# A change to a kernel

A Trainium2 kernel in raw Bass. Each change is traced through the code before it is run; then its result is given, and at the end why.

## The inputs

From the reference program:

~~~python
kernel_name = 'mk_decoder_postln_d1_seqx_r4_9bbc1a'
~~~

The reference program's inputs, by name, type and shape:

~~~text
x: float32 [8, 256, 512]
ctx_512: float32 [8, 256, 128]
L0_attn_Wq: float32 [512, 512]
L0_attn_Wk: float32 [512, 128]
L0_attn_Wv: float32 [512, 128]
L0_attn_Wo: float32 [512, 512]
L0_xattn_Wq: float32 [512, 512]
L0_xattn_Wkv_expand: float32 [1024, 128]
L0_xattn_Wout: float32 [512, 512]
L0_ffn_amp_w: float32 [512, 512]
L0_ffn_amp_b: float32 [512]
L0_ffn_ph_w: float32 [512, 512]
L0_ffn_ph_b: float32 [512]
L0_ffn_ent_w: float32 [2, 512, 2048]
L0_ffn_ent_b: float32 [2, 2048]
L0_ffn_ent_pw: float32 [2, 2048, 512]
L0_ffn_ent_pb: float32 [2, 512]
L0_ffn_path_w: float32 [2, 2, 512, 512]
L0_ffn_path_b: float32 [2, 2, 512]
L0_ffn_phase: float32 [2, 2, 512]
L0_ffn_ln3_g: float32 [2, 512]
L0_ffn_ln3_b: float32 [2, 512]
L0_ffn_ln4_g: float32 [2, 512]
L0_ffn_ln4_b: float32 [2, 512]
~~~

## The kernel

This version passes the check below. Parts that the changes do not touch are left out, as marked.

~~~python
from contextlib import ExitStack
import concourse.bass as bass
from concourse import mybir
F32 = mybir.dt.float32
F32R = mybir.dt.float32r
BF16 = mybir.dt.bfloat16
ALU = mybir.AluOpType
ACT = mybir.ActivationFunctionType
AX = mybir.AxisListType
P = 128
B, S, D = 8, 256, 512
L = 128
NH, HD = 16, 32
NKV = 4
KT = D // P
TT = S // P
HG = P // HD
NG = NH // HG
EW = 4 * D
ET = EW // P
NL, NP = 2, 2
BT = 4
NB = B * S // (BT * P)
EPS = 1e-5
SCALE = HD ** -0.5
MASKED = -1e30
SQRT_HALF = 0.5 ** 0.5
PI = 3.141592653589793
MOD_LINKS = 8
KV = NKV * HD
OFF_K = 0
OFF_V = OFF_K + KT * KV
OFF_Q = OFF_V + KT * KV
OFF_CKV = OFF_Q + KT * D
OFF_WO = OFF_CKV + 2 * D
OFF_CQ = OFF_WO + KT * D
OFF_COUT = OFF_CQ + KT * D
W_ATT = OFF_COUT + KT * D
OFF_AMP, OFF_PH = 0, KT * D
OFF_ENT = [2 * KT * D, 4 * KT * D]
OFF_PATH = [3 * KT * D, 5 * KT * D]
W_FFN = 6 * KT * D
class Plan:
    def __init__(self, full, drained, s_hi=None):
        self.full, self.drained = full + [s_hi], drained + [None]
        self.base = [1] * len(self.full)
        self.count = [0] * len(self.full)
        self.per = [0] * len(self.full)
        self.at = {}
        self.ring = 0
    def after(self, it=0):
        p = Plan(self.full[:-1], self.drained[:-1], self.full[-1])
        p.base = [b + it * n + c for b, n, c in zip(self.base, self.per, self.count)]
        p.ring = self.ring
        return p
    def loop(self):
        self.per = list(self.count)
        return self
    def take(self, name, bank):
        self.count[bank] += 1
        self.at[name] = (bank, self.count[bank])
    def take_hi(self, name):
        self.take(("hi", name), len(self.full) - 1)
    def bank(self, name):
        return self.at[name][0]
    def value(self, it, name):
        bank, k = self.at[name]
        return it * self.per[bank] + (self.base[bank] + k)
    def begin(self, eng):
        for sem in self.full + self.drained:
            if sem is not None:
                eng.sem_inc(sem, 1)
class Banks:
    def __init__(self, eng, plan, it):
        self.eng, self.plan, self.it = eng, plan, it
    def wait_free(self, name):
        self.eng.wait_ge(self.plan.drained[self.plan.bank(name)], self.plan.value(self.it, name) - 1)
    def wait_full(self, name):
        self.eng.wait_ge(self.plan.full[self.plan.bank(name)], self.plan.value(self.it, name))
    def wait_hi(self, name):
        self.wait_full(("hi", name))
    def wait_drained(self, name):
        self.eng.wait_ge(self.plan.drained[self.plan.bank(name)], self.plan.value(self.it, name))
    def filled(self, name, ins):
        ins.then_inc(self.plan.full[self.plan.bank(name)], 1)
    def drain(self, name, ins):
        ins.then_inc(self.plan.drained[self.plan.bank(name)], 1)
def groups_of(cross, nxt):
    return (list(range(NG)) if cross else []) + (list(range(NG, 2 * NG)) if nxt else [])
def schedule(cross, nxt, proj):
    n = len(groups_of(cross, nxt))
    ev = []
    if cross:
        ev += [("ck", 0), ("ck", 1), ("wo", 0), ("wo", 1)]
    if nxt:
        ev += [("sv", 0), ("sv", 1)]
    if cross:
        ev += [("x1t", 0)]
    if nxt:
        ev += [("sq", 1)]
    if cross:
        ev += [("x1t", 1)]
    if nxt:
        ev += [("sq", 2)]
    if cross:
        ev += [("cq", 0), ("cq", 1)]
    for i in range(n + 2):
        ev.append(("step", i))
        if i == 0 and cross:
            ev += [("cq", 2), ("cq", 3), ("ck", 2), ("ck", 3)] + [("cv", t) for t in range(TT)]
        if i == 0 and nxt:
            ev.append(("sq", 3))
        if i == 0 and not cross:
            ev.append(("weights", 0))
        if i == 1 and not cross:
            ev.append(("weights", 1))
        if i == n - 2 and cross and nxt:
            ev.append(("wout", 0))
        if i == n - 1 and cross and nxt:
            ev.append(("wout", 1))
        if i == n and proj:
            ev.append(("sk", 0))
    if cross and not nxt:
        ev += [("wout", 0), ("wout", 1)]
    if proj:
        ev.append(("sq", 0))
    return ev
N_RING = 5
T_BANKS, O_BANK = (5, 6), 7
SPLIT = ("sk", "sq", "ck", "x1t", "cq")
def attention_plan(plan, cross, nxt, proj):
    def ring(name):
        plan.take(name, plan.ring % N_RING)
        plan.ring += 1
    n = len(groups_of(cross, nxt))
    for kind, i in schedule(cross, nxt, proj):
        if kind == "step":
            if i < n:
                for j in range(HG):
                    ring(("S", i, j))
            for js in ((0, 1), (2, 3)):
                if 1 <= i <= n:
                    for j in js:
                        plan.take(("T", i - 1, j), T_BANKS[j % 2])
                if i >= 2 and js[0] == 0:
                    plan.take(("O", i - 2), O_BANK)
        elif kind != "weights":
            ring((kind, i))
            if kind in SPLIT:
                plan.take_hi((kind, i))
    return plan
def wait_alone(eng, sem, value, s_passed):
    eng.wait_ge(sem, value)
    eng.sem_inc(s_passed, 1)
def split_products(t, out, lhs, rhs, kts, first=True, last=True):
    for n, k in enumerate(kts):
        for m, (a, b) in enumerate(((0, 0), (0, 1), (1, 0))):
            ins = t.matmul(out, lhs(a, k), rhs(b, k), start=first and n == 0 and m == 0,
                           stop=last and n == len(kts) - 1 and m == 2, skip_group_check=True)
    return ins
def build(nc, A):
    with ExitStack() as whole:
        def sem(name):
            return whole.enter_context(nc.semaphore(name))
        def sb(ctx, name, shape, dt=F32):
            return ctx.enter_context(nc.sbuf_tensor(name, shape, dt))
        banks = [whole.enter_context(nc.psum_tensor(f"bank{i}", [P, 512], F32)) for i in range(8)]
# ... lines 168 to 172 left out
        with ExitStack() as ctx:
            W = sb(ctx, "w_ffn", [P, 2, W_FFN], F32R)
# ... lines 175 to 180 left out
def attention_phase(nc, ctx, sb, sem, A, banks, x2, ident, s_const, s_passed):
    W = sb(ctx, "w_att", [P, 2, W_ATT], F32R)
    xT_raw = x2[:, (B - 1) * TT:, :].rearrange("p t (k s) -> p (t k) s", k=KT // TT)
    xT = sb(ctx, "xT", [P, 2, KT, S], F32R)
# ... lines 185 to 188 left out
    sv = sb(ctx, "sv", [P, TT, KV])
    cqT = sb(ctx, "cqT", [P, 2, NG, S], F32R)
    ckT = sb(ctx, "ckT", [P, 2, NG, S], F32R)
    cv = sb(ctx, "cv", [P, TT, D])
    PW = S // 2 + S
    RING = 2 * HG
# ... lines 195 to 210 left out
    ident16 = sb(ctx, "ident16", [P, P], BF16)
    mask16 = sb(ctx, "mask16", [P, 2, P], BF16)
    s_xT, s_ctx, s_x = sem("s_xT"), sem("s_ctx"), sem("s_x")
    s_x0 = sem("s_x0")
    s_xh, s_xs = sem("s_xh"), sem("s_xs")
# ... lines 216 to 226 left out
    PRO = [("sk", 0), ("sq", 0)]
# ... lines 228 to 231 left out
    FIRST, LOOP, SECOND_LAST, LAST = (0, 1, 1), (1, 1, 1), (1, 1, 0), (1, 0, 0)
# ... lines 233 to 241 left out
    def every_iteration(eng, body):
        body(-1, plan_first, *FIRST)
        with eng.Fori(0, B - 2) as b:
            body(b, plan_loop, *LOOP)
        body(B - 2, plan_6, *SECOND_LAST)
        body(B - 1, plan_7, *LAST)
    def group_number(b, groups, i):
        return b * (2 * NG) + (NG + groups[i] + 1)
    x2f = x2[:, :, :].rearrange("p t d -> p (t d)")
# ... lines 251 to 261 left out
    KEYS, QUERIES, VALUES = 1, 1 + KT, 2 + KT
    LOTS = [(0, KEYS), (KEYS, VALUES), (VALUES, VALUES + 6), (VALUES + 6, len(pieces))]
    with nc.Block() as block:
        @block.sync
        def _(q):
# ... lines 267 to 269 left out
            def load(what, b):
                dst, src, s_ = {"xT": (xT_raw[:, :, :], xT_of, s_xT), "ctx": (ctx_raw[:, :], ctx_of, s_ctx),
                                "x": (xres[:, :, :], x_of, s_x)}[what]
                q.dma_start(dst, src[b]).then_inc(s_, 16)
            def load_weights(n):
                _, dst, src = matrices[n]
                k = dst.shape[1] // src.shape[1]
                q.dma_start(dst.rearrange("p (k n) -> p k n", k=k), src.rearrange("(k p) n -> p k n", p=P)).then_inc(s_wraw[n], 16)
# ... lines 278 to 286 left out
            load("x", 0)
            def next_loads(b, last):
                wait_alone(q, s_cs, b + 1, s_passed)
                load("ctx", b + 1)
                if not last:
                    wait_alone(q, s_xs, b + 2, s_passed)
                    load("xT", b + 2)
                wait_alone(q, s_norm, b * (2 * TT) + 2 * TT, s_passed)
                load("x", b + 1)
            with q.Fori(0, B - 2) as b:
# ... lines 297 to 299 left out
        def _(g):
            plan_pro.begin(g)
            g.memset(ident[:, :], 0.0).then_inc(s_const, 1)
            g.memset(ident16[:, :], 0.0).then_inc(s_const, 1)
            g.memset(mask16[:, :, :], 0.0).then_inc(s_const, 1)
            g.memset(half[:, :], -0.5).then_inc(s_const, 1)
            g.wait_ge(s_const, 4)
            for m in (ident, ident16):
                g.affine_select(out=m[:, :], in_=m[:, :], compare_op=ALU.not_equal, fill=1.0, base=0,
                                pattern=[[-1, P]], channel_multiplier=1).then_inc(s_const, 1)
            g.affine_select(out=mask16[:, :, :], in_=mask16[:, :, :], compare_op=ALU.is_ge, fill=MASKED, base=0,
                            pattern=[[0, 2], [-1, P]], channel_multiplier=1).then_inc(s_const, 1)
            def split(hi, lo, raw, s_h, s_l, n):
                g.tensor_scalar(hi, raw, 1.0, 1.0, ALU.mult, ALU.mult).then_inc(s_h, 1)
                g.wait_ge(s_h, n)
                g.tensor_tensor(lo, raw, hi.bitcast(F32), ALU.subtract).then_inc(s_l, 1)
            def split_x(b):
                wait_alone(g, s_xT, b * 16 + 16, s_passed)
                split(xT[:, 0, :, :], xT[:, 1, :, :], xT_raw[:, :, :], s_xh, s_xs, b)
            def split_ctx(b):
                wait_alone(g, s_ctx, b * 16 + 16, s_passed)
                split(ctxT[:, 0, :], ctxT[:, 1, :], ctx_raw[:, :], s_ch, s_cs, b + 1)
            def body(b, plan, cross, nxt, proj):
                k = Banks(g, plan, b)
                groups = groups_of(cross, nxt)
                def copies(i):
                    n = group_number(b, groups, i)
                    wait_alone(g, s_rden, n, s_passed)
                    src = rden[:, i % 2, :, :].rearrange("p (j o) t -> p t j o", o=1).broadcast_to([P, TT, HG, HD])
                    g.tensor_scalar(rwide[:, i % 2, :, :].rearrange("p t (j d) -> p t j d", j=HG), src, 1.0, 1.0, ALU.mult, ALU.mult).then_inc(s_wide, 1)
                def split_output(i):
                    k.wait_drained(("O", i))
                    g.sem_inc(s_passed, 1)
                    oT = oT_cross if groups[i] < NG else oT_self
                    t = groups[i] % NG
                    split(oT[:, 0, t, :], oT[:, 1, t, :], o32[:, i % 2, :], s_oh, s_os, group_number(b, groups, i))
                def rstd_of(ai, i):
                    n = b * (2 * TT) + (ai * TT + i + 1)
                    wait_alone(g, s_agg, n, s_passed)
                    g.tensor_scalar(rstd[:, i, 0:1], mv[:, i, 1:2], EPS, None, ALU.add).then_inc(s_var, 1)
                    g.wait_ge(s_var, n)
                    g.tensor_tensor(rstd[:, i, 1:2], rstd[:, i, 0:1], half[:, :], ALU.pow).then_inc(s_rstd, 1)
                for kind, i in schedule(cross, nxt, proj):
                    if kind == "wo":
                        rstd_of(0, i)
                    elif kind == "wout":
                        rstd_of(1, i)
                    elif kind == "step":
                        if 1 <= i <= len(groups):
                            copies(i - 1)
                        if i >= 2:
                            split_output(i - 2)
                    elif (kind, i) == ("sq", KT - 1) and proj:
                        k.wait_full((kind, i))
                        split_x(b + 2)
                        if not cross:
                            split_ctx(0)
                    elif (kind, i) == ("cv", TT - 1) and nxt:
                        k.wait_full((kind, i))
                        split_ctx(b + 1)
            every_iteration(g, body)
        @block.scalar
        def _(s):
            def weights(lot):
                for n, off, raw in pieces[slice(*lot)]:
                    s.wait_ge(s_wraw[n], 16)
                    s.activation(W[:, 0, off:off + D], raw, ACT.Copy).then_inc(s_whi, 1)
            def hi(k, name, out, scale=1.0):
                k.wait_full(name)
                src = banks[k.plan.bank(name)][:, 0:512 if len(out.shape) == 3 else S]
                if len(out.shape) == 3:
                    src = src.rearrange("p (k s) -> p k s", k=KT)
                s.activation(out, src, ACT.Copy, scale=scale).then_inc(s_hi, 1)
            def values(k, name, out):
                k.wait_full(name)
                k.drain(name, s.activation(out, banks[k.plan.bank(name)][:, 0:out.shape[1]], ACT.Copy))
            def projection(k, kind, i):
                if kind == "sk":
                    hi(k, (kind, i), skT[:, 0, :])
                elif kind == "sq":
                    hi(k, (kind, i), sqT[:, 0, i, :], SCALE)
                elif kind == "ck":
                    hi(k, (kind, i), ckT[:, 0, i, :])
                elif kind == "cq":
                    hi(k, (kind, i), cqT[:, 0, i, :], SCALE)
                elif kind == "x1t":
                    hi(k, (kind, i), x1T[:, 0, :, i * P:(i + 1) * P])
                elif kind == "sv":
# ... lines 388 to 396 left out
            projection(k, "sq", 0)
            def body(b, plan, cross, nxt, proj):
                k = Banks(s, plan, b)
                groups = groups_of(cross, nxt)
                def step(i):
                    if 1 <= i <= len(groups):
                        k.wait_full(("T", i - 1, 0))
                        k.drain(("T", i - 1, 0), s.activation(probT[:, ((i - 1) % 2) * HG, :], banks[plan.bank(("T", i - 1, 0))][:, 0:PW], ACT.Copy))
                    if i >= len(groups):
                        return
                    for j in range(HG):
                        slot = (i % 2) * HG + j
                        s.wait_ge(s_max, b * (2 * NG * HG) + (NG + groups[i]) * HG + j + 1)
                        bank = banks[plan.bank(("S", i, j))]
                        s.activation(prob[:, slot, 0:P], bank[:, 0:P], ACT.Exp, bias=nmax[:, slot, 0:1], accum_out=den[:, i % 2, j, 0:1])
                        k.drain(("S", i, j), s.activation(prob[:, slot, P:PW], bank[:, P:PW], ACT.Exp, bias=nmax[:, slot, 1:2],
                                                          accum_out=den[:, i % 2, j, 1:2]))
                for kind, i in schedule(cross, nxt, proj):
                    if kind == "step":
                        step(i)
                    elif kind == "weights":
                        weights(LOTS[2 + i])
                    else:
                        projection(k, kind, i)
            every_iteration(s, body)
        @block.vector
        def _(v):
            def weights(lot):
                for i in range(*lot):
                    _, off, raw = pieces[i]
                    v.wait_ge(s_whi, i + 1)
                    v.tensor_tensor(W[:, 1, off:off + D], raw, W[:, 0, off:off + D].bitcast(F32), ALU.subtract).then_inc(s_wlo, 1)
            def lo(k, name, hi, out, scale=1.0):
                k.wait_hi(name)
                src = banks[k.plan.bank(name)][:, 0:512 if len(out.shape) == 3 else S]
                if len(out.shape) == 3:
                    src = src.rearrange("p (k s) -> p k s", k=KT)
                k.drain(name, v.scalar_tensor_tensor(out, src, scale, hi.bitcast(F32), ALU.mult, ALU.subtract))
            def projection(k, kind, i):
                if kind == "sk":
                    lo(k, (kind, i), skT[:, 0, :], skT[:, 1, :])
                elif kind == "sq":
                    lo(k, (kind, i), sqT[:, 0, i, :], sqT[:, 1, i, :], SCALE)
                elif kind == "ck":
                    lo(k, (kind, i), ckT[:, 0, i, :], ckT[:, 1, i, :])
                elif kind == "cq":
                    lo(k, (kind, i), cqT[:, 0, i, :], cqT[:, 1, i, :], SCALE)
                elif kind == "x1t":
                    lo(k, (kind, i), x1T[:, 0, :, i * P:(i + 1) * P], x1T[:, 1, :, i * P:(i + 1) * P])
            v.wait_ge(s_x0, 1)
            v.tensor_tensor(xT[:, 1, :, :], xT_raw[:, :, :], xT[:, 0, :, :].bitcast(F32), ALU.subtract).then_inc(s_xs, 1)
            weights(LOTS[0])
            k = Banks(v, plan_pro, 0)
            weights(LOTS[1])
            projection(k, "sk", 0)
            projection(k, "sq", 0)
            def body(b, plan, cross, nxt, proj):
                k = Banks(v, plan, b)
                groups = groups_of(cross, nxt)
                def maxima(i, j):
                    slot = (i % 2) * HG + j
                    k.wait_full(("S", i, j))
                    bank = banks[plan.bank(("S", i, j))]
                    v.tensor_reduce(nmax[:, slot, 0:1], bank[:, 0:P], AX.X, ALU.max, negate=True)
                    v.tensor_reduce(nmax[:, slot, 1:2], bank[:, P:PW], AX.X, ALU.max, negate=True).then_inc(s_max, 1)
                def probT_tile(i, j):
                    k.wait_full(("T", i, j))
                    k.drain(("T", i, j), v.tensor_copy(probT[:, (i % 2) * HG + j, :], banks[plan.bank(("T", i, j))][:, 0:PW]))
                def reciprocals(i):
                    k.wait_drained(("S", i, HG - 1))
                    v.reciprocal(rden[:, i % 2, :, :], den[:, i % 2, :, :]).then_inc(s_rden, 1)
                def output(i):
                    n = group_number(b, groups, i)
                    k.wait_full(("O", i))
                    bank = banks[plan.bank(("O", i))]
                    v.tensor_copy(rT[:, i % 2, :], bank[:, S:2 * S]).then_inc(s_rT, 1)
                    v.wait_ge(s_rT, n)
                    if i >= 2:
                        v.wait_ge(s_os, n - 2)
                    k.drain(("O", i), v.tensor_tensor(o32[:, i % 2, :], bank[:, 0:S], rT[:, i % 2, :], ALU.mult))
                def step(i):
                    n = len(groups)
                    if i < n:
                        maxima(i, 0)
                    if 1 <= i <= n:
                        probT_tile(i - 1, 1)
                    if i < n:
                        for j in range(1, HG):
                            maxima(i, j)
                    if 1 <= i <= n:
                        reciprocals(i - 1)
                    if i >= 2:
                        output(i - 2)
                    if 1 <= i <= n:
                        probT_tile(i - 1, 2)
                        probT_tile(i - 1, 3)
                def add_and_measure(ai, i):
                    name, n = (("wo", "wout")[ai], i), b * (2 * TT) + (ai * TT + i + 1)
                    k.wait_full(name)
                    if ai == 0:
                        v.wait_ge(s_x, b * 16 + 16)
                    else:
                        v.wait_ge(s_norm, b * (2 * TT) + (i + 1))
                    k.drain(name, v.tensor_tensor(xres[:, i, :], banks[plan.bank(name)][:, :], xres[:, i, :], ALU.add))
                    k.wait_drained(name)
                    v.bn_stats(stats[:, i, :], xres[:, i, :]).then_inc(s_bn, 1)
                    wait_alone(v, s_bn, n, s_passed)
                    v.bn_aggr(mv[:, i, :], stats[:, i, :]).then_inc(s_agg, 1)
                def normalise(ai, i, out):
                    v.wait_ge(s_rstd, b * (2 * TT) + (ai * TT + i + 1))
                    v.tensor_scalar(out, xres[:, i, :], mv[:, i, 0:1], rstd[:, i, 1:2], ALU.subtract, ALU.mult).then_inc(s_norm, 1)
                ready = None
                for kind, i in schedule(cross, nxt, proj):
                    if kind == "step":
                        step(i)
                    elif kind == "weights":
                        weights(LOTS[2 + i])
                    elif kind == "wo":
                        add_and_measure(0, i)
                        normalise(0, i, xres[:, i, :])
# ... lines 517 to 525 left out
            every_iteration(v, body)
            v.wait_ge(s_norm, B * 2 * TT)
        @block.tensor
        def _(t):
            def feature_major(k, name, w, src, kts):
                k.wait_free(name)
                k.filled(name, split_products(t, banks[k.plan.bank(name)][:, 0:S], w, src, kts))
            def token_major(k, name, src, w, kts, width):
                k.wait_free(name)
                k.filled(name, split_products(t, banks[k.plan.bank(name)][:, 0:width], src, w, kts))
            def weight(off, h, row, first, n):
                return W[:, h, off + row * D + first:off + row * D + first + n]
            def projection(k, kind, i):
                name, tok = (kind, i), slice(i * P, (i + 1) * P)
                if kind == "sk":
                    feature_major(k, name, lambda h, c: W[:, h, OFF_K + c * KV:OFF_K + (c + 1) * KV], lambda h, c: xT[:, h, c, :], range(KT))
                elif kind == "sv":
                    token_major(k, name, lambda h, c: xT[:, h, c, tok], lambda h, c: W[:, h, OFF_V + c * KV:OFF_V + (c + 1) * KV], range(KT), KV)
                elif kind == "sq":
                    feature_major(k, name, lambda h, c: weight(OFF_Q, h, c, i * P, P), lambda h, c: xT[:, h, c, :], range(KT))
                elif kind == "ck":
                    feature_major(k, name, lambda h, c: weight(OFF_CKV, h, 0, i * P, P), lambda h, c: ctxT[:, h, :], [0])
                elif kind == "cv":
                    token_major(k, name, lambda h, c: ctxT[:, h, tok], lambda h, c: weight(OFF_CKV, h, 1, 0, D), [0], D)
                elif kind == "cq":
                    feature_major(k, name, lambda h, c: weight(OFF_CQ, h, c, i * P, P), lambda h, c: x1T[:, h, c, :], range(KT))
            k = Banks(t, plan_pro, 0)
            t.wait_ge(s_xs, 1)
            t.wait_ge(s_wlo, KEYS)
            projection(k, "sk", 0)
            t.wait_ge(s_wlo, QUERIES)
            projection(k, "sq", 0)
            t.wait_ge(s_wlo, VALUES)
            t.wait_ge(s_const, 7)
            def body(b, plan, cross, nxt, proj):
                k = Banks(t, plan, b)
                groups = groups_of(cross, nxt)
                def scores(i):
                    g = groups[i] % NG
                    qT, kT = (cqT, lambda h: ckT[:, h, g, :]) if groups[i] < NG else (sqT, lambda h: skT[:, h, :])
                    if groups[i] < NG:
                        k.wait_drained(("cq", g))
                        k.wait_drained(("ck", g))
                    elif g > 0:
                        k.wait_drained(("sq", g))
                    bank = [banks[plan.bank(("S", i, j))] for j in range(HG)]
                    for j in range(HG):
                        k.wait_free(("S", i, j))
                        diag = bank[j][:, :].rearrange("p (a b c) -> p a b c", a=2, b=2)[:, :, 0, :]
                        t.matmul(diag, ident16[:, :], mask16[:, :, :], start=True, stop=False, skip_group_check=True)
                    for qt in range(TT):
                        for m, (x, y) in enumerate(((0, 0), (0, 1), (1, 0))):
                            for j in range(HG):
                                rows = slice(HD * j, HD * (j + 1))
                                ins = t.matmul(bank[j][:, P * qt:P * qt + P * (qt + 1)], qT[rows, x, g, qt * P:(qt + 1) * P],
                                               kT(y)[rows, 0:P * (qt + 1)], start=False, stop=qt == TT - 1 and m == 2, skip_group_check=True)
                                if qt == TT - 1 and m == 2:
                                    k.filled(("S", i, j), ins)
                def transposes(i, j):
                    k.wait_drained(("S", i, j))
                    k.wait_free(("T", i, j))
                    bank = banks[plan.bank(("T", i, j))]
                    for c in range(3):
                        ins = t.transpose(bank[:, c * P:(c + 1) * P], prob[:, (i % 2) * HG + j, c * P:(c + 1) * P], ident[:, :])
                    k.filled(("T", i, j), ins)
                def outputs(i):
                    g = groups[i] % NG
                    k.wait_free(("O", i))
                    bank = banks[O_BANK]
                    for j in range(HG):
                        k.wait_drained(("T", i, j))
                    for kt in range(2):
                        for j in range(HG):
                            v_ = cv[:, kt, HD * (HG * g + j):HD * (HG * g + j + 1)] if groups[i] < NG else sv[:, kt, HD * j:HD * (j + 1)]
                            t.matmul(bank[HD * j:HD * (j + 1), kt * P:S], v_, probT[:, (i % 2) * HG + j, kt * S:S + kt * P],
                                     start=kt == 0, stop=kt == 1, skip_group_check=True)
                    t.wait_ge(s_wide, group_number(b, groups, i))
                    for qt in range(TT):
                        ins = t.transpose(bank[:, S + qt * P:S + (qt + 1) * P], rwide[:, i % 2, qt, :], ident[:, :])
                    k.filled(("O", i), ins)
                def project_out(ai, i):
                    name, off, oT = ((("wo", i), OFF_WO, oT_self), (("wout", i), OFF_COUT, oT_cross))[ai]
                    k.wait_free(name)
                    for c in range(KT):
                        if i == 0:
                            t.wait_ge(s_os, b * (2 * NG) + (ai * NG + c + 1))
                        ins = split_products(t, banks[plan.bank(name)][:, :], lambda h, c: oT[:, h, c, i * P:(i + 1) * P],
                                             lambda h, c: weight(off, h, c, 0, D), [c], first=c == 0, last=c == KT - 1)
                    k.filled(name, ins)
                for kind, i in schedule(cross, nxt, proj):
                    if kind == "step":
                        if i < len(groups):
                            scores(i)
                        if 1 <= i <= len(groups):
                            transposes(i - 1, 0)
                            transposes(i - 1, 1)
                        if i >= 2:
                            outputs(i - 2)
                        if 1 <= i <= len(groups):
                            transposes(i - 1, 2)
                            transposes(i - 1, 3)
                    elif kind == "wo":
                        project_out(0, i)
                    elif kind == "wout":
                        project_out(1, i)
                    elif kind == "x1t":
                        t.wait_ge(s_norm, b * (2 * TT) + (i + 1))
                        k.wait_free((kind, i))
                        for c in range(KT):
                            ins = t.transpose(banks[plan.bank((kind, i))][:, c * P:(c + 1) * P], xres[:, i, c * P:(c + 1) * P], ident[:, :])
                        k.filled((kind, i), ins)
                    elif kind != "weights":
# ... lines 638 to 642 left out
                        if (kind, i) == ("cq", 0):
                            for u in range(TT):
                                k.wait_drained(("x1t", u))
                        projection(k, kind, i)
            every_iteration(t, body)
def fusion_phase(nc, ctx, sb, sem, A, banks, W, bias, x2, xT, ident, s_passed):
    R, HR = 4, 2
# ... lines 650 to 656 left out
    NM = NP * KT
    mod = sb(ctx, "mod", [P, NL * NM])
    turns = sb(ctx, "turns", [P, NL * NM])
    diag = t32[:, :, :].rearrange("p z (c j) -> p (z c) j", j=P)
# ... lines 661 to 680 left out
    MOD_BANKS = (KT + 1, KT + 2)
    layers = W[:, :, 2 * KT * D:].rearrange("p h (l z c) -> p h l z c", l=NL, z=2)
    gates = W[:, :, 0:2 * KT * D].rearrange("p h (l c) -> p h l c", l=2)
    SUM_LINKS = 3 + 3 * KT
    AUX = 2 * KT
    FIN = 3 * KT
    AHEAD = {s_lo.name: R, s_prod.name: R, s_tile.name: 1, s_acc.name: 1, s_t32.name: 1}
    ahead = lambda s_: AHEAD[s_.name]
    def own(k):
        return slice(k * P, (k + 1) * P)
    with nc.Block() as block:
# ... lines 692 to 695 left out
                def load(kt):
                    wait_alone(q, s_lo, l * ET + (kt + 1 - R + ahead(s_lo)), s_passed)
                    wait_alone(q, s_prod, l * ET + (kt + 1 - R + ahead(s_prod)), s_passed)
                    q.dma_start(raw[:, kt % R, 0, :], A["ent_wT"][l, kt * P:(kt + 1) * P, :]).then_inc(s_raw[kt % R], 16)
                    q.dma_start(raw[:, kt % R, 1, :], A["ent_pw"][l, kt * P:(kt + 1) * P, :]).then_inc(s_raw[kt % R], 16)
                def load_aux(n):
                    if n < 2:
                        wait_alone(q, s_t32, l * KT + ahead(s_t32), s_passed)
                    elif n - 2 < KT:
                        wait_alone(q, s_wlo, l * (2 * KT) + (n - 1), s_passed)
                    else:
                        wait_alone(q, s_t32, l * KT + (n - 1 - KT + ahead(s_t32)), s_passed)
                    if n < KT:
                        q.dma_start(aux[:, n % 2, 0, :], A["gate_w"][l, n * P:(n + 1) * P, :]).then_inc(s_aux[n % 2], 16)
                    else:
                        k = n - KT
                        q.dma_start(aux[:, n % 2, :, :], A["path_w"][l, :, k * P:(k + 1) * P, :].rearrange("w p d -> p w d")).then_inc(s_aux[n % 2], 16)
# ... lines 713 to 746 left out
        def _(s):
# ... lines 748 to 753 left out
            with s.Fori(0, NL) as l:
                def finished(z, k):
                    if z:
                        s.wait_ge(s_t32, l * KT + (k + 1 + ahead(s_t32)))
                    else:
                        s.wait_ge(full[k], l + 2)
                    s.activation(layers[:, 0, l, z, k * D:(k + 1) * D], t32[:, k % 2, :] if z else banks[k][:, :], ACT.Copy).then_inc(s_whi, 1)
                for kt in range(ET):
                    s.wait_ge(s_raw[kt % R], l * (32 * ET // R) + 32 * (kt // R + 1))
# ... lines 763 to 777 left out
        def _(v):
            links = {}
            def link(ins, sem_, before=0):
                links[sem_.name] = links.get(sem_.name, 0) + 1
                ins.then_inc(sem_, 1)
                v.wait_ge(sem_, before + links[sem_.name])
            for i in range(BT):
# ... lines 785 to 787 left out
                if i == 0:
                    M = 1.5 * 2 ** 23
# ... lines 790 to 799 left out
            with v.Fori(0, NL) as l:
                def spread():
                    col = mod[:, :].rearrange("p (l c o) -> p l c o", l=NL, o=1)[:, l, :, :].broadcast_to([P, NM, P])
                    v.wait_ge(s_wlo, l * (2 * KT) + 1)
                    one = ident[:, :].rearrange("p (o j) -> p o j", o=1).broadcast_to([P, NM, P])
                    v.tensor_tensor(diag[:, :, :], one, col, ALU.mult).then_inc(s_diag, 1)
                def path_bias():
                    v.wait_ge(s_small, l * 32 + 32)
                    v.wait_ge(s_mfull, l + 1)
                    for w in range(NP):
                        link(v.tensor_tensor(pbias[:, w, :], pbias[:, w, :], banks[MOD_BANKS[w]][:, :], ALU.mult), s_sum, l * SUM_LINKS)
                    link(v.tensor_tensor(bias[:, 2 * l + 1, :], pbias[:, 0, :], pbias[:, 1, :], ALU.add), s_sum, l * SUM_LINKS)
                def lo_of_path(k):
                    v.wait_ge(s_whi, l * FIN + (KT + k + 1))
                    v.tensor_tensor(layers[:, 1, l, 1, k * D:(k + 1) * D], t32[:, k % 2, :],
                                    layers[:, 0, l, 1, k * D:(k + 1) * D].bitcast(F32), ALU.subtract).then_inc(s_wlo, 1)
                def path(k):
                    n = KT + k
                    v.wait_ge(s_aux[n % 2], l * (16 * AUX // 2) + 16 * (n // 2 + 1))
                    a = aux[:, n % 2, :, :]
                    for w in range(NP):
                        link(v.tensor_tensor(a[:, w, :], a[:, w, :], banks[MOD_BANKS[w]][:, :], ALU.mult), s_sum, l * SUM_LINKS)
                    link(v.tensor_tensor(a[:, 0, own(k)], a[:, 0, own(k)], ident[:, :], ALU.add), s_sum, l * SUM_LINKS)
                    if k >= 2:
                        v.wait_ge(s_wlo, l * (2 * KT) + (KT + k - 1))
                    v.tensor_tensor(t32[:, k % 2, :], a[:, 0, :], a[:, 1, :], ALU.add).then_inc(s_t32, 1)
                def gate_lo(n):
                    v.wait_ge(s_whi, l * FIN + (n + 1))
                    v.tensor_tensor(gates[:, 1, l, n * D:(n + 1) * D], aux[:, n % 2, 0, :],
                                    gates[:, 0, l, n * D:(n + 1) * D].bitcast(F32), ALU.subtract).then_inc(s_wlo, 1)
# ... lines 830 to 850 left out
        def _(t):
# ... lines 852 to 855 left out
            with t.Fori(0, NL) as l:
# ... lines 857 to 877 left out
                t.wait_ge(drained[KT], l + 1)
                t.matmul(banks[KT][:, :], ones[:, :], acc[:, :], start=True, stop=True).then_inc(full[KT], 1)
def ffn_order(last):
    UN = 2 * NL * BT
    order = [("mm", 0), ("mm", 1)]
    for u in range(2, UN + 2):
        if u < UN:
            order.append(("mm", u))
        if not last and u == 2:
            order += [("xt", i) for i in range(BT)]
        if u - 2 < UN - BT:
            order.append(("tr", u - 2))
    return order + ([] if last else [(w, m) for m in range(KT) for w in ("ph", "amp")])
def ffn_phase(nc, ctx, sb, sem, A, banks, W, bias, x2, xT, ident, s_passed):
    BS = BT * P
    UN = 2 * NL * BT
# ... lines 894 to 898 left out
    HT = 4
# ... lines 900 to 902 left out
    NCOL = 2 * KT + 2 * (2 * NL - 1) * KT
# ... lines 904 to 926 left out
    LN = UN + BT
    plan_pro = Plan(full, drained)
    def ring(plan, names):
        for name in names:
            plan.take(name, plan.ring % 8)
            plan.ring += 1
        return plan
# ... lines 934 to 937 left out
    def every_block(eng, body):
        with eng.Fori(0, NB - 1) as b:
            body(b, plan_body, False)
        body(NB - 1, plan_last, True)
    def gain(s, k):
        c = 2 * KT + 2 * KT * s + k
        return cols[:, c:c + 1]
    def shift(s, k):
        c = 2 * KT + 2 * KT * s + KT + k
        return cols[:, c:c + 1]
    with nc.Block() as block:
# ... lines 949 to 956 left out
            def body(b, plan, load):
                if load:
                    Banks(q, plan, b).wait_full(("xt", BT - 1))
                    q.sem_inc(s_passed, 1)
                    q.dma_start(xb[:, :, :], blocks[:, b + 2, :, :]).then_inc(s_xb, 16)
                for i in range(BT):
                    wait_alone(q, s_fin, b * BT + (i + 1), s_passed)
                    q.dma_start(out[b * BT + i], y[:, i, :]).then_inc(s_out, 16)
# ... lines 965 to 970 left out
        def _(g):
# ... lines 972 to 977 left out
            g.wait_ge(s_ln, 32)
            def body(b, plan, last):
                def rstd_of(n):
                    i = (n - 1) % BT
                    m = b * LN + n
                    wait_alone(g, s_agg, m, s_passed)
                    g.tensor_scalar(rstd[:, i, 0:1], mv[:, i, 1:2], EPS, None, ALU.add).then_inc(s_var, 1)
                    g.wait_ge(s_var, m)
                    g.tensor_tensor(rstd[:, i, 1:2], rstd[:, i, 0:1], nhalf[:, :], ALU.pow).then_inc(s_rstd, 1)
                def lo(u):
                    i = u % BT
                    g.wait_ge(s_hhi, b * (UN - BT) + (u + 1))
                    g.tensor_tensor(hT[:, 1, :, i * P:(i + 1) * P], ht[:, u % HT, :, :],
                                    hT[:, 0, :, i * P:(i + 1) * P].bitcast(F32), ALU.subtract).then_inc(s_hlo, 1)
                def residual(i):
                    x = x2[:, b * BT + i, :]
                    g.tensor_tensor(x, x, lnb[:, :], ALU.add).then_inc(s_res, 1)
                spare = (0, 1, UN - 2, UN - 1)
                for u in range(UN):
                    if 2 <= u < UN - BT + 2:
                        lo(u - 2)
                    rstd_of(u + 1)
                    if u in spare:
                        residual(spare.index(u))
                for i in range(BT):
                    rstd_of(UN + i + 1)
            every_block(g, body)
        @block.scalar
        def _(s):
            s.wait_ge(s_c, 4)
            s.wait_ge(s_cols, 16)
            def x2T_hi(k, i):
                k.wait_full(("xt", i))
                bank = banks[k.plan.bank(("xt", i))][:, :].rearrange("p (k s) -> p k s", k=KT)
                s.activation(xT[:, 0, :, i * P:(i + 1) * P], bank, ACT.Copy).then_inc(s_hi, 1)
# ... lines 1013 to 1027 left out
            gates(Banks(s, plan_pro, 0), 0)
            def body(b, plan, last):
                k = Banks(s, plan, b)
                def hT_of(u):
                    k.wait_full(("tr", u))
                    if u >= HT:
                        s.wait_ge(s_hlo, b * (UN - BT) + (u - HT + 1))
                    bank = banks[plan.bank(("tr", u))]
                    for c in range(KT):
                        ins = s.activation(ht[:, u % HT, c, :], bank[:, c * P:(c + 1) * P], ACT.Identity,
                                           bias=shift(u // BT, c), scale=gain(u // BT, c))
                    k.drain(("tr", u), ins)
                    k.wait_drained(("tr", u))
                    i = u % BT
                    s.activation(hT[:, 0, :, i * P:(i + 1) * P], ht[:, u % HT, :, :], ACT.Copy).then_inc(s_hhi, 1)
                for kind, n in ffn_order(last):
                    if kind == "tr":
                        hT_of(n)
                    elif kind == "xt":
                        x2T_hi(k, n)
                if not last:
                    gates(k, b + 1)
            every_block(s, body)
        @block.vector
        def _(v):
            v.wait_ge(s_cols, 16)
            v.tensor_scalar(half_ampb[:, :], cols[:, 0:KT], 0.5, None, ALU.mult).then_inc(s_c, 1)
            def x2T_lo(k, i, n):
                v.wait_ge(s_hi, n)
                bank = banks[k.plan.bank(("xt", i))][:, :].rearrange("p (k s) -> p k s", k=KT)
                k.drain(("xt", i), v.tensor_tensor(xT[:, 1, :, i * P:(i + 1) * P], bank, xT[:, 0, :, i * P:(i + 1) * P].bitcast(F32), ALU.subtract))
            def h0(k, block, m):
                n = block * KT + (m + 1)
                k.wait_drained(("amp", m))
                v.wait_ge(s_sin, n)
                v.scalar_tensor_tensor(wave[:, m % 2, :], amp[:, m % 2, :], 1.0, wave[:, m % 2, :], ALU.add, ALU.mult).then_inc(s_h0, 1)
                v.wait_ge(s_h0hi, n)
                v.scalar_tensor_tensor(hT[:, 1, m, :], wave[:, m % 2, :], SQRT_HALF, hT[:, 0, m, :].bitcast(F32), ALU.mult, ALU.subtract).then_inc(s_h0lo, 1)
            k = Banks(v, plan_pro, 0)
            for m in range(KT):
                h0(k, 0, m)
            def body(b, plan, last):
                k = Banks(v, plan, b)
                def statistics(i, n):
                    v.bn_stats(stats[:, i, :], y[:, i, :]).then_inc(s_bn, 1)
                    wait_alone(v, s_bn, b * LN + n, s_passed)
                    v.bn_aggr(mv[:, i, :], stats[:, i, :]).then_inc(s_agg, 1)
                def normalise(i, n, s_done):
                    v.wait_ge(s_rstd, b * LN + n)
                    v.tensor_scalar(y[:, i, :], y[:, i, :], mv[:, i, 0:1], rstd[:, i, 1:2], ALU.subtract, ALU.mult).then_inc(s_done, 1)
                def unit(u):
                    s_, i = divmod(u, BT)
                    k.wait_full(("mm", u))
                    if s_ == 0:
                        v.wait_ge(s_out, b * (16 * BT) + 1)
                    k.drain(("mm", u), v.tensor_tensor(y[:, i, :], banks[plan.bank(("mm", u))][:, :], bias[:, s_, :], ALU.add))
                    if u >= 1:
                        normalise((u - 1) % BT, u, s_norm)
                    k.wait_drained(("mm", u))
                    statistics(i, u + 1)
                def finish(i):
                    n = b * BT + (i + 1)
                    v.wait_ge(s_norm, b * UN + (UN - BT + i + 1))
                    v.tensor_tensor(y[:, i, :], y[:, i, :], lng[:, :], ALU.mult).then_inc(s_g, 1)
                    v.wait_ge(s_g, n)
                    v.wait_ge(s_res, n)
                    v.tensor_tensor(y[:, i, :], y[:, i, :], x2[:, b * BT + i, :], ALU.add).then_inc(s_sum, 1)
                    v.wait_ge(s_sum, n)
                    statistics(i, UN + i + 1)
                for kind, n in ffn_order(last):
                    if kind == "mm":
                        unit(n)
                    elif kind == "xt":
                        x2T_lo(k, n, b * BT + (n + 1))
                normalise(BT - 1, UN, s_norm)
                for i in range(BT):
                    finish(i)
                    if i >= 1:
                        normalise(i - 1, UN + i, s_fin)
                    if not last:
                        h0(k, b + 1, i)
                normalise(BT - 1, UN + BT, s_fin)
            every_block(v, body)
        @block.tensor
        def _(t):
            def x2T(k, i):
                k.wait_free(("xt", i))
                for c in range(KT):
                    ins = t.transpose(banks[k.plan.bank(("xt", i))][:, c * P:(c + 1) * P], xb[:, i, c * P:(c + 1) * P], ident[:, :])
                k.filled(("xt", i), ins)
            def gate(k, name, m):
                off = {"amp": OFF_AMP, "ph": OFF_PH}[name]
                k.wait_free((name, m))
                k.filled((name, m), split_products(t, banks[k.plan.bank((name, m))][:, :],
                                                   lambda h, c: W[:, h, off + c * D + m * P:off + c * D + (m + 1) * P],
                                                   lambda h, c: xT[:, h, c, :], range(KT)))
            k = Banks(t, plan_pro, 0)
            for m in range(KT):
                gate(k, "ph", m)
                gate(k, "amp", m)
            def body(b, plan, last):
                k = Banks(t, plan, b)
                def mm(u, cs):
                    s_, i = divmod(u, BT)
                    off = (OFF_ENT, OFF_PATH)[s_ % 2][s_ // 2]
                    if cs[0] == 0:
                        k.wait_free(("mm", u))
                    ins = split_products(t, banks[plan.bank(("mm", u))][:, :], lambda h, c: hT[:, h, c, i * P:(i + 1) * P],
                                         lambda h, c: W[:, h, off + c * D:off + (c + 1) * D], cs, first=cs[0] == 0, last=cs[-1] == KT - 1)
                    if cs[-1] == KT - 1:
                        k.filled(("mm", u), ins)
                def transpose_norm(u):
                    t.wait_ge(s_norm, b * UN + (u + 1))
                    k.wait_free(("tr", u))
                    for c in range(KT):
                        ins = t.transpose(banks[plan.bank(("tr", u))][:, c * P:(c + 1) * P], y[:, u % BT, c * P:(c + 1) * P], ident[:, :])
                    k.filled(("tr", u), ins)
                for c in range(KT):
                    t.wait_ge(s_h0lo, b * KT + (c + 1))
                    for u in (0, 1):
                        mm(u, [c])
                for kind, n in ffn_order(last):
                    if kind == "mm" and n >= 2:
                        if n >= BT:
                            t.wait_ge(s_hlo, b * (UN - BT) + (n - BT + 1))
                        mm(n, list(range(KT // 2)))
                        if n == 2 and not last:
                            t.wait_ge(s_xb, b * 16 + 16)
                            for i in range(BT):
                                x2T(k, i)
                        if n - 2 < UN - BT:
                            transpose_norm(n - 2)
                        mm(n, list(range(KT // 2, KT)))
                    elif kind in ("ph", "amp"):
                        if (kind, n) == ("ph", 0):
                            for i in range(BT):
                                k.wait_drained(("xt", i))
                        gate(k, kind, n)
# ... lines 1166 to 1172 left out
    wo = a["attn_Wo"].reshape(NKV, NH // NKV, HD, D).transpose(1, 0, 2, 3).reshape(D, D)
# ... lines 1174 to 1198 left out
def kernel(**inputs):
    import concourse.bacc as bacc
    from concourse.bass_utils import run_bass_kernel_spmd
    nc = bacc.Bacc("TRN2", target_bir_lowering=False, num_devices=1)
    arrays = layout(inputs)
    A = {n: nc.dram_tensor(f"in_{n}", v.shape, mybir.dt.from_np(v.dtype), kind="ExternalInput").ap() for n, v in arrays.items()}
    A["out"] = nc.dram_tensor("out", (B, S, D), F32, kind="ExternalOutput").ap()
    build(nc, A)
    r = run_bass_kernel_spmd(nc, [{f"in_{n}": v for n, v in arrays.items()}], core_ids=[0])
    return r.results[0]["out"]
~~~

## The check

Each version is built for the chip and then run in the instruction-level simulator with its race detector on. The run must end, and the outputs must be finite and agree with the reference within bounds. A version can fail by a data race, a semaphore race, a deadlock, NaN or inf, wrong values, a read of memory that it has not written, or a refusal by the build. The simulator fills memory that was never written with NaN and refuses most reads of bytes that still belong to an earlier tile.

## Change 1, to the kernel above

~~~diff
--- before.py
+++ after.py
@@ -89,37 +89,20 @@
     return (list(range(NG)) if cross else []) + (list(range(NG, 2 * NG)) if nxt else [])
 def schedule(cross, nxt, proj):
     n = len(groups_of(cross, nxt))
-    ev = []
     if cross:
-        ev += [("ck", 0), ("ck", 1), ("wo", 0), ("wo", 1)]
-    if nxt:
-        ev += [("sv", 0), ("sv", 1)]
-    if cross:
-        ev += [("x1t", 0)]
-    if nxt:
-        ev += [("sq", 1)]
-    if cross:
-        ev += [("x1t", 1)]
-    if nxt:
-        ev += [("sq", 2)]
-    if cross:
-        ev += [("cq", 0), ("cq", 1)]
+        ev = [("ck", 0), ("ck", 1), ("wo", 0), ("wo", 1)] + ([("sq", 1)] if nxt else []) + [("ck", 2), ("x1t", 0)]
+        ev += ([("sq", 2), ("sv", 0)] if nxt else []) + [("x1t", 1)] + ([("sv", 1)] if nxt else []) + [("ck", 3), ("cq", 0), ("cq", 1)]
+        after = {0: [("cq", 2)], 1: [("cq", 3), ("cv", 0), ("cv", 1)]}
+        if nxt:
+            after[0] += [("sq", 3)]
+            after[6], after[7] = [("wout", 0)], [("wout", 1)]
+    else:
+        ev = [("sv", 0), ("sv", 1), ("sq", 1), ("sq", 2)]
+        after = {0: [("sq", 3), ("weights", 0)], 1: [("weights", 1)]}
+    if proj:
+        after[n] = [("sk", 0)]
     for i in range(n + 2):
-        ev.append(("step", i))
-        if i == 0 and cross:
-            ev += [("cq", 2), ("cq", 3), ("ck", 2), ("ck", 3)] + [("cv", t) for t in range(TT)]
-        if i == 0 and nxt:
-            ev.append(("sq", 3))
-        if i == 0 and not cross:
-            ev.append(("weights", 0))
-        if i == 1 and not cross:
-            ev.append(("weights", 1))
-        if i == n - 2 and cross and nxt:
-            ev.append(("wout", 0))
-        if i == n - 1 and cross and nxt:
-            ev.append(("wout", 1))
-        if i == n and proj:
-            ev.append(("sk", 0))
+        ev += [("step", i)] + after.get(i, [])
     if cross and not nxt:
         ev += [("wout", 0), ("wout", 1)]
     if proj:
@@ -349,7 +332,7 @@
                             copies(i - 1)
                         if i >= 2:
                             split_output(i - 2)
-                    elif (kind, i) == ("sq", KT - 1) and proj:
+                    elif (kind, i) == (("sv", TT - 1) if cross else ("sq", KT - 1)) and proj:
                         k.wait_full((kind, i))
                         split_x(b + 2)
                         if not cross:
@@ -478,10 +461,11 @@
                     n = len(groups)
                     if i < n:
                         maxima(i, 0)
+                        maxima(i, 1)
                     if 1 <= i <= n:
                         probT_tile(i - 1, 1)
                     if i < n:
-                        for j in range(1, HG):
+                        for j in range(2, HG):
                             maxima(i, j)
                     if 1 <= i <= n:
                         reciprocals(i - 1)
@@ -560,27 +544,30 @@
             def body(b, plan, cross, nxt, proj):
                 k = Banks(t, plan, b)
                 groups = groups_of(cross, nxt)
+                def query_tile(bank, qT, kT, g, qt, heads):
+                    for x, y in ((0, 0), (0, 1), (1, 0)):
+                        last = []
+                        for j in heads:
+                            rows = slice(HD * j, HD * (j + 1))
+                            last.append(t.matmul(bank[j][:, P * qt:P * qt + P * (qt + 1)], qT[rows, x, g, qt * P:(qt + 1) * P],
+                                                 kT(y)[rows, 0:P * (qt + 1)], start=False, stop=qt == TT - 1 and (x, y) == (1, 0), skip_group_check=True))
+                    return last
                 def scores(i):
                     g = groups[i] % NG
                     qT, kT = (cqT, lambda h: ckT[:, h, g, :]) if groups[i] < NG else (sqT, lambda h: skT[:, h, :])
-                    if groups[i] < NG:
-                        k.wait_drained(("cq", g))
-                        k.wait_drained(("ck", g))
-                    elif g > 0:
-                        k.wait_drained(("sq", g))
+                    own = [plan.bank(("S", i, j)) for j in range(HG - 1)]
+                    for name in ([("cq", g), ("ck", g)] if groups[i] < NG else [("sq", g)] if g > 0 else []):
+                        if plan.bank(name) not in own:
+                            k.wait_drained(name)
                     bank = [banks[plan.bank(("S", i, j))] for j in range(HG)]
-                    for j in range(HG):
-                        k.wait_free(("S", i, j))
-                        diag = bank[j][:, :].rearrange("p (a b c) -> p a b c", a=2, b=2)[:, :, 0, :]
-                        t.matmul(diag, ident16[:, :], mask16[:, :, :], start=True, stop=False, skip_group_check=True)
-                    for qt in range(TT):
-                        for m, (x, y) in enumerate(((0, 0), (0, 1), (1, 0))):
-                            for j in range(HG):
-                                rows = slice(HD * j, HD * (j + 1))
-                                ins = t.matmul(bank[j][:, P * qt:P * qt + P * (qt + 1)], qT[rows, x, g, qt * P:(qt + 1) * P],
-                                               kT(y)[rows, 0:P * (qt + 1)], start=False, stop=qt == TT - 1 and m == 2, skip_group_check=True)
-                                if qt == TT - 1 and m == 2:
-                                    k.filled(("S", i, j), ins)
+                    for heads in (range(HG - 1), [HG - 1]):
+                        for j in heads:
+                            k.wait_free(("S", i, j))
+                            diag = bank[j][:, :].rearrange("p (a b c) -> p a b c", a=2, b=2)[:, :, 0, :]
+                            t.matmul(diag, ident16[:, :], mask16[:, :, :], start=True, stop=False, skip_group_check=True)
+                        query_tile(bank, qT, kT, g, 0, heads)
+                    for j, ins in enumerate(query_tile(bank, qT, kT, g, 1, range(HG))):
+                        k.filled(("S", i, j), ins)
                 def transposes(i, j):
                     k.wait_drained(("S", i, j))
                     k.wait_free(("T", i, j))
~~~

### Trace

1. The diff, hunk by hunk.
- `schedule`: reorders the projections. This moves ring banks 0 to 4, the `s_hi` counts, and the producers of `sqT`, `ckT`, `cqT`, `cv`, `sv`.
- GpSimd body: in cross iterations the trigger of `split_x(b + 2)` becomes `("sv", 1)` instead of `("sq", 3)`. It touches `xT`, `xT_raw`, `s_xT`, `s_xh`, `s_xs`.
- Vector step: `maxima(i, 1)` moves ahead of `probT_tile(i - 1, 1)`. It touches `nmax`, `s_max` and the T bank drains.
- Tensor `scores`: heads 0..2 start before head 3, and the `cq`/`ck`/`sq` waits are skipped when the name's bank is in `own`.

2. The schedule by hand.
- FIRST (0,1,1), n = 4: sv0, sv1, sq1, sq2, step0, sq3, weights0, step1, weights1, step2, step3, step4, sk0, step5, sq0.
- LOOP (1,1,1), n = 8: ck0, ck1, wo0, wo1, sq1, ck2, x1t0, sq2, sv0, x1t1, sv1, ck3, cq0, cq1, step0, cq2, sq3, step1, cq3, cv0, cv1, step2, ..., step6, wout0, step7, wout1, step8, sk0, step9, sq0.
- Ring takes in LOOP: ck 4, wo 2, sq 4, x1t 2, sv 2, cq 4, cv 2, S 32, wout 2, sk 1. The total is 55, the number the old order also takes.
- LAST, n = 4: ck0, ck1, wo0, wo1, ck2, x1t0, x1t1, ck3, cq0, cq1, step0, cq2, step1, cq3, cv0, cv1, step2 to step5, wout0, wout1.
The tensor, scalar, vector and GpSimd bodies and the plan walk this one list, so the counts and the `s_hi` numbering agree.

3. Do the first scores still follow the prologue's sk0 and sq0, for which `scores` has no wait? The prologue takes banks 0 and 1. FIRST gives sv0 0, sv1 1, sq1 2, sq2 3, and S(0,0..3) 4, 0, 1, 2. `wait_free` of sv0 covers sk0 on bank 0, and `wait_free` of sv1 covers sq0 on bank 1. Both precede the first query tile.

4. Is a skipped wait in `scores` covered? If `plan.bank(name)` is in `own`, the name was taken earlier on that bank. `wait_free(("S", i, j))` waits for `value - 1` drains there, which includes that name's drain. The loop over `range(HG - 1)` performs all three waits before `query_tile(..., 0, heads)`. Head 3's bank is not in `own`, so a name there keeps its explicit wait. cq3 is taken before step 3, and in the loop sq3 before step 7. In FIRST, sq3 comes before step 3. The skip is sound.

5. Are the mask and accumulation still correct per bank? Each head's bank gets the `start=True` mask matmul first, then only `start=False` products. The PSUM page of the Trainium skill says that the clear covers the bank in the written quadrants. Head 3 is a different bank from heads 0..2, so its later start clears none of their bits. The last item returned by `query_tile` at qt = 1 is the (1,0) product for each head, and those carry `filled`. This closes.

6. Can the vector reorder deadlock? `maxima(i, 1)` waits for S(i,1) full. The tensor queue issues `scores(i)` before the transposes of i-1. For step i, `scores(i)` may wait for ring banks of S(i-1,·), drained by scalar after `s_max` counts that vector gave in step i-1. No wait there needs `probT_tile(i - 1, 1)` of the current step. T drains are needed only by transposes 2 and 3, later in the tensor order. There is no cycle.

7. Whose data is in `xT` when? In FIRST, b = -1: sv and sq1..sq3 read batch 0. Then `split_x(1)` runs after sq3 is full (not cross), and sk0, sq0 read batch 1. In LOOP b = 0, sv0, sv1, sq1, sq2 and sq3 read batch 1 from the single `xT` buffer, and `split_x(2)` replaces it for the closing sk0 and sq0.

8. Does the new trigger wait for every reader of batch 1? In b = 0 the GpSimd line is `(kind, i) == (("sv", TT - 1) if cross else ("sq", KT - 1))`, so it waits for sv1 full and calls `split_x(2)`. Tensor order puts sq1, sq2 and sv0 before sv1, so those are covered. The skill's TensorE page says that matmuls complete in program order. sq3 stands after step0, later than sv1, and still reads `lambda h, c: xT[:, h, c, :]`. The full count of sv1 says nothing about sq3.

9. Might another wait hold `split_x(2)` back? It has only `wait_alone(g, s_xT, 48, s_passed)`. That load is issued in `next_loads(0)` after `s_cs >= 1` and `s_xs >= 2`. `split_ctx(0)` and `split_x(1)` both come from b = -1, so the load can land before sq3 is even issued. Between sv1 and sq3 the tensor queue has ck3, cq0, cq1, all of `scores(0)` and cq2. GpSimd meanwhile runs `tensor_scalar` into `xT[:, 0]` and `tensor_tensor` into `xT[:, 1]`. No semaphore counted by sq3 is waited for by GpSimd before these writes, nor does the printed sq3 path wait for `s_xs`. Lines 638 to 642 are left out before tensor `projection`, but a wait there for the new `s_xs` would only make sq3 read the wrong batch, and cannot delay the GpSimd writes. The write of batch 2 and the read of batch 1 are unordered, in every loop trip 0 to 5.

10. Is cv ready for `outputs(0)` at step 2? Around step 2 the ring is cq3 p, cv0 p+1, cv1 p+2, S(2,0) p+3, S(2,1) p+4, S(2,2) p+5, S(2,3) p+6. `wait_free` of S(2,2) covers cq3 and S(2,3) covers cv0. cv1's bank is next reused at p+7, S(3,0). `outputs(0)` waits for T(0,j) drains, which scalar and vector give in their step 1, before cv1 in list order. The transposes of (1,0) and (1,1) wait for S(1,·) drains, also earlier. The kt = 1 matmuls then read `cv[:, 1, ...]` with no printed wait for its copy. Previously cv preceded scalar's step 1, whose T(0,0) drain covered it if scalar makes the copy. The line that dispatches the copy is left out, so this is a second likely unordered pair.

11. Remaining places, briefly. `split_ctx(b + 1)` still waits for cv1 full, after all four ck reads of `ctxT`, in tensor order. x1T is still guarded by both x1t drains before cq0. The early ck2 and ck3 overwrite `ckT` only after their own matmuls, which follow the previous iteration's scores on the tensor queue. These hold.

12. Weighing: the surest fault is step 9, first reachable in loop trip 0: GpSimd writes of `xT` against the tensor reads of sq3. Step 10 is of the same kind and comes later in the same trip. Wrong queries would follow as well, but the race detector should report the unordered accesses first. No deadlock or build refusal was found. The forecast is a data race on `xT`.

Verdict before the run: it fails with a data race (chance of passing: 3 in 100).

### Result

The version failed with a data race.

~~~text
RaceCondition: Single-core race (core 0)
READ(xT) without proper synchronization with prior op WRITE(xT) which is Pool instruction #33, but this READ is only synchronized with Pool instructions through #32.
Prior Instruction I-216 :  PL TensorScalarPtr out=[dt.float32r@xT_set:[[2048, 128], [1, 1024]]] in=[dt.float32@x2_set+7168:[[8192, 128], [1, 1024]], 1, 1] op0=AluOpType.mult reverse0=False op1=AluOpType.mult reverse1=False apply_transpose=False is_tensor_scalar_addr=False is_scalar_tensor_tensor=False is_tensor_tensor_scan=False negate_second_output=False  update:S[s_xh]++1
Current Instruction I-2690 :  PE Matmult wait:S[s1_drained4]>=R[PE_tmp_2544] out=[dt.float32@bank4_set:[[512, 128], [1, 256]]] in=[dt.float32r@xT_set:[[2048, 128], [1, 256]], dt.float32r@w_att_set+1408:[[20480, 128], [1, 128]]] start_tensor_calc=True stop_tensor_calc=False tile_size=(128, 128) tile_position=(0, 0) 
~~~

## Trying a fix

Step 9: Pool #33 (I-216) is `split_x` writing `xT`; I-2690 is sq3's first product, since `w_att_set+1408` is `OFF_Q` 1024 plus 384, on bank4. Restore the sq3 trigger. Step 10's cv1 pair needs a drain wait: the printed vector `projection` has no cv copy.

~~~diff
--- before.py
+++ after.py
@@ -333,5 +333,5 @@
                         if i >= 2:
                             split_output(i - 2)
-                    elif (kind, i) == (("sv", TT - 1) if cross else ("sq", KT - 1)) and proj:
+                    elif (kind, i) == ("sq", KT - 1) and proj:
                         k.wait_full((kind, i))
                         split_x(b + 2)
@@ -579,4 +579,6 @@
                     g = groups[i] % NG
                     k.wait_free(("O", i))
+                    if i == 0 and cross:
+                        k.wait_drained(("cv", TT - 1))
                     bank = banks[O_BANK]
                     for j in range(HG):
~~~

sq3 is the last reader of the old `xT` in both lists, so its full count orders every read before the split. The cv1 wait comes before the first value product; its producer stands before step 2 on tensor and scalar, so no cycle forms, and cv0 is covered by S(2,3)'s bank. No count changes. The remaining risk is a left-out line, such as the vector dispatch, that relied on the old order; a pass is likely. Chance of passing: 86 in 100.

The patched version passed the check.

The run confirms the patched version as a whole, which was not run on a chip. The restored trigger cures the fault on `xT`; it gives up the earlier start of `split_x` in the loop trips and keeps the new schedule. The wait for cv1 was not tested alone, so its need is not proven by a run. The forecast's "on tensor and scalar" guesses at the left-out scalar dispatch for cv. No further place to mend shows.

## Why change 1 failed

The rule comes from the code: the single `xT` may be refilled only after the last reader of the batch it holds; `sk0` and `sq0` at the end of the list read the next batch. Before the change the trigger was sq3, already that last reader, so its full count protected the refill. A chip is open to the same fault: the Trainium skill's architecture page says that engines synchronize only through semaphores and calls unsynced access a real hazard. sq3 could use batch b + 2 or a mixture (not run).

The trace in hindsight. The forecast was right. Steps 8 and 9 decided it, and they hold. One sentence of step 6 is false as written: "T drains are needed only by transposes 2 and 3". `outputs` also waits for all four T drains, and `transposes(i, 0)` and `transposes(i, 1)` wait through `wait_free` for the drains of T(i - 1, 2) and T(i - 1, 3). All of these waits also come after `scores(i)` in the tensor order, so the finding of no deadlock stands.

The runs do not settle step 10. By the ring, S(2,3) covers cv0 and cv1's bank returns only at S(3,0), so `outputs(0)` lacks a printed wait for cv1. That the copy falls after scalar's step 1 rests on the left-out dispatch; a race there is likely, but no run showed it. The patched version waits for the cv1 drain in `outputs` when `i == 0 and cross`, so that pair is ordered there whichever engine makes the copy.

To carry over. When a schedule is reordered around a buffer that another engine refills in place, find in the new list, for each variant, the last reader of the buffer's old contents, and check that the refill is ordered after it and after the readers before it. Here one wait for sq3 does this, because matmuls complete in program order. Recheck also the reads that were ordered only by the old positions, such as those of `cv` here.
